# A change to a kernel

A Trainium2 kernel in raw Bass. Each change is traced through the code before it is run; then its result is given, and at the end why.

## The inputs

From the reference program:

~~~python
kernel_name = 'mk_xattn_seq_d2_seqx_r4_2d4f19'
~~~

The reference program's inputs, by name, type and shape:

~~~text
x: float32 [16, 100, 512]
ctx_2048: float32 [16, 361, 512]
mask_Bx1xSxS2_ff0: float32 [16, 1, 100, 361]
mask_BxS2_bf1: bool [16, 361]
L0_xattn_Wq: float32 [512, 512]
L0_xattn_bq: float32 [512]
L0_xattn_Wk: float32 [512, 128]
L0_xattn_bk: float32 [128]
L0_xattn_Wv: float32 [512, 128]
L0_xattn_bv: float32 [128]
L0_xattn_Wo: float32 [512, 512]
L0_xattn_bo: float32 [512]
L0_xattn_gamma: float32 [512]
L0_xattn_beta: float32 [512]
L1_xattn_Wq: float32 [512, 512]
L1_xattn_Wk: float32 [512, 512]
L1_xattn_Wv: float32 [512, 512]
L1_xattn_Wo: float32 [512, 512]
L1_xattn_ln_gamma: float32 [512]
L1_xattn_ln_beta: float32 [512]
L1_xattn_gate: float32 [1]
~~~

## The kernel

This version passes the check below. Parts that the changes do not touch are left out, as marked.

~~~python
from contextlib import ExitStack
import concourse.bass as bass
from concourse import mybir
F32 = mybir.dt.float32
F32R = mybir.dt.float32r
U8 = mybir.dt.uint8
ALU = mybir.AluOpType
ACT = mybir.ActivationFunctionType
P = 128
BIG = 3.0e38
def wait_from(engine, semaphore, count):
    if not isinstance(count, int) or count > 0:
        engine.wait_ge(semaphore, count)
def two_layer_cross_attention(nc, x_rows, x_cols, ctx_rows, ctx_cols, mask0, mask1,
                              wq0, wk0, wv0, wo0, wq1, wk1, wv1, wo1, columns, rows, identity, repeat, out):
    NB, T, D = x_rows.shape
    S = ctx_rows.shape[1]
    C = D // P
    KVH, HD0 = 8, 16
    GR = D // (KVH * HD0)
    HD1 = 32
    SC = 3
    SP = -(-S // SC)
    SE = S + (S & 1)
    SW = 364
    PW = (SC - 1) * SP + P
    NH = 48
    HALF = 8
    NHALF = NH // HALF
    NJ = 4
    NPAIR, L0P = NH // 2, 16
    ACT_OUTS, DVE_OUTS = 16, 8
    NPR = 6
# ... lines 34 to 36 left out
    with ExitStack() as ctx:
        def sb(name, shape, dt=F32):
            return ctx.enter_context(nc.sbuf_tensor(name, shape, dt))
        def sem(name):
            return ctx.enter_context(nc.semaphore(name))
        WQ0 = sb("WQ0", [P, C, D])
        WO0 = sb("WO0", [P, C, D])
        WQ1 = sb("WQ1", [P, C, D])
        WO1 = sb("WO1", [P, C, D])
# ... lines 46 to 49 left out
        COLS = sb("COLS", [P, GR + 1 + 2 * C])
        BQ0, BK0, G1, B1 = (COLS[:, 0:GR], COLS[:, GR:GR + 1], COLS[:, GR + 1:GR + 1 + C],
                            COLS[:, GR + 1 + C:GR + 1 + 2 * C])
        ROWS = sb("ROWS", [P, P + 3 * D + 1])
        BV0, BO0, G0, B0 = (ROWS[:, 0:P], ROWS[:, P:P + D], ROWS[:, P + D:P + 2 * D], ROWS[:, P + 2 * D:P + 3 * D])
        GT = ROWS[:, P + 3 * D:P + 3 * D + 1]
        ident = sb("ident", [P, P])
        mhalf = sb("mhalf", [P, SC])
        AT = sb("AT", [P, C, SW])
        TH, TL = sb("TH", [P, C, SW], F32R), sb("TL", [P, C, SW], F32R)
        CST, CMV, CVE, CRS = sb("CST", [P, SC, 6]), sb("CMV", [P, SC, 2]), sb("CVE", [P, SC]), sb("CRS", [P, SC])
        K1HL = sb("K1HL", [P, 2, 2, SW], F32R)
        K1F = sb("K1F", [P, SW])
        RSB, KB, VBC, GB, ONES = (sb("RSB", [P, SW]), sb("KB", [P, C]), sb("VBC", [P, C]), sb("GB", [P, D]),
                                  sb("ONES", [P, P]))
        K1S = sb("K1S", [P, NJ, C, SW], F32R)
        V1 = sb("V1", [P, SC, D])
        NAT = V1
        KHL = sb("KHL", [P, 2, SW], F32R)
        V0T = sb("V0T", [P, SC * SP])
        K0S = sb("K0S", [P, 4, SW], F32R)
        V0P = sb("V0P", [P, SC, KVH, 3 * HD0])
        XT = sb("XT", [P, C, T])
        QHL = sb("QHL", [P, 2, GR, T], F32R)
        Q1S = sb("Q1S", [P, NJ, C, T], F32R)
        RP = sb("RP", [P, 2, P], F32R)
        Q0S = sb("Q0S", [P, 4, GR, T], F32R)
        MK0, MU, MK1 = sb("MK0", [P, S]), sb("MU", [P, S], U8), sb("MK1", [P, S])
        PR = sb("PR", [P, NPR, PW])
        MN, SM = sb("MN", [P, NH]), sb("SM", [P, NH])
        PT = sb("PT", [P, 2, HALF, SC * T])
        DG = V0T
        V1_flat = V1[:, :, :].rearrange("p a b -> p (a b)")
        PT_flat = PT[:, :, :, :].rearrange("p a b c -> p (a b c)")
        WV1_AT = HALF * SC * T
        RSM = sb("RSM", [P, 16])
        SX = sb("SX", [P, C, P])
        RI = SX[:, :, :].rearrange("p a b -> p (a b)")
        OT = sb("OT", [P, C, T])
        R0, Y = sb("R0", [P, D]), sb("Y", [P, D])
        YST, YMV, YVE, YRS = sb("YST", [P, 6]), sb("YMV", [P, 2]), sb("YVE", [P, 1]), sb("YRS", [P, 1])
        YT = OT
        WK1_raw = PT_flat[:, 0:C * D].rearrange("p (c n) -> p c n", c=C)
        WV1_raw = PT_flat[:, WV1_AT:WV1_AT + C * D].rearrange("p (c n) -> p c n", c=C)
        k_scr = nc.dram_tensor("k_scr", (2, 2, P // 2, SW), F32, kind="Internal").ap()
        k1_scr = nc.dram_tensor("k1_scr", (2, 2, P, 2, SW), F32, kind="Internal").ap()
        q_scr = nc.dram_tensor("q_scr", (2, P, GR * T), F32, kind="Internal").ap()
        SCO = ctx.enter_context(nc.psum_tensor("SCO", [P, 3, 512], F32))
        TP = ctx.enter_context(nc.psum_tensor("TP", [P, 2, 512], F32))
        OA = ctx.enter_context(nc.psum_tensor("OA", [P, 512], F32))
        PJ = ctx.enter_context(nc.psum_tensor("PJ", [P, 2, 512], F32))
        l_k0, l_v0, l_q1, l_k1, l_v1, l_o = (sem("l_k0"), sem("l_v0"), sem("l_q1"), sem("l_k1"), sem("l_v1"),
                                             sem("l_o"))
        l_sm, l_row, l_rp = sem("l_sm"), sem("l_row"), sem("l_rp")
        l_ct, l_nat, l_xt, l_xn = sem("l_ct"), sem("l_nat"), sem("l_xt"), sem("l_xn")
        l_mk0, l_mk1 = sem("l_mk0"), sem("l_mk1")
        kst, kld, qld = ([sem(f"{n}{par}") for par in range(2)] for n in ("kst", "kld", "qld"))
        k1st, k1ld = ([sem(f"{n}{half}") for half in range(2)] for n in ("k1st", "k1ld"))
        qst, ost, l_id = sem("qst"), sem("ost"), sem("l_id")
        rep_id, rep_mm, rep_act, rep_dve = sem("rep_id"), sem("rep_mm"), sem("rep_act"), sem("rep_dve")
        k0w_h, v0w_h, k1w_h, v1w_h = sem("k0w_h"), sem("v0w_h"), sem("k1w_h"), sem("v1w_h")
        k0w_l, v0w_l, k1w_l, v1w_l, w_q0 = sem("k0w_l"), sem("v0w_l"), sem("k1w_l"), sem("v1w_l"), sem("w_q0")
        gate_t, w_q0b, pad_zero, nat_zero = sem("gate_t"), sem("w_q0b"), sem("pad_zero"), sem("nat_zero")
        wk_g, wk_cm, wk_c, wv_g, wv_cm, wv_c = (sem("wk_g"), sem("wk_cm"), sem("wk_c"), sem("wv_g"), sem("wv_cm"),
                                                sem("wv_c"))
# ... lines 115 to 130 left out
        pv, sums_t, inv, attn = sem("pv"), sem("sums_t"), sem("inv"), sem("attn")
        xb, out0_mm, res, y_st, y_mv, y_ve, y_rs = (sem("xb"), sem("out0_mm"), sem("res"), sem("y_st"),
                                                    sem("y_mv"), sem("y_ve"), sem("y_rs"))
        y_n, y_ok, yt_mm, yt_ev = sem("y_n"), sem("y_ok"), sem("yt_mm"), sem("yt_ev")
        q1_mm, q1_h, q1_l, out1_mm, fin = sem("q1_mm"), sem("q1_h"), sem("q1_l"), sem("out1_mm"), sem("fin")
        met_dve, met_pool, met_sp = sem("met_dve"), sem("met_pool"), sem("met_sp")
        def spans(counts):
            ends = {}
            at = 0
            for k in sorted(counts):
                ends[k] = (at, at + counts[k])
                at += counts[k]
            return ends
# ... lines 144 to 154 left out
        REP_BANK = (SCO[:, 2, 0:C * T], TP[:, 0, 0:C * T], TP[:, 1, 0:C * T], SCO[:, 0, 0:C * T])
        def dve_copies(p):
            return p % 4 == 1 if p < L0P else p % 2 == 1
        def copied_out(b, p):
            done = sum(dve_copies(q) for q in range(p + 1))
            if dve_copies(p):
                return pt_dve, DVE_OUTS * b + done
            return pt_act, ACT_OUTS * b + p + 1 - done
        def head0(k):
            return k % 2, 2 * (k // 16) + k // 2 % 2, k // 8 % 2, k // 4 % 2
        def flat(w):
            return w[:, :, :].rearrange("p c n -> p (c n)")
        block = ctx.enter_context(nc.Block())
        @block.sync
        def _(sp):
            def load_ctx_cols(q):
                sp.dma_start(AT[:, :, 0:S], ctx_cols[q]).then_inc(l_ct, 16)
            def load_ctx_rows(q):
                full = (SC - 1) * SP
                sp.dma_start(NAT[0:SP, 0:SC - 1, :],
                             ctx_rows[q, 0:full, :].rearrange("(c p) d -> p c d", p=SP)).then_inc(l_nat, 16)
                sp.dma_start(NAT[0:S - full, SC - 1, :], ctx_rows[q, full:S, :]).then_inc(l_nat, 16)
# ... lines 177 to 200 left out
            def store_keys1(b, m):
                sp.wait_ge(k1_h, 4 * b + m + 1)
                sp.wait_ge(k1_l, 4 * b + m + 1)
                dst = k1_scr[:, m // 2, :, m % 2, :].rearrange("h p s -> p h s")
                sp.dma_start(dst, K1HL[:, m % 2, :, :].bitcast(F32)).then_inc(k1st[m // 2], 16)
            def load_keys1(b, half):
                sp.wait_ge(k1st[half], 32 * b + 32)
                for term in range(4):
                    src = k1_scr[term % 2, half].rearrange("(j d) m f -> d j (m f)", d=HD1)
                    dst = K1S[32 * term:32 * term + 32, :, 2 * half:2 * half + 2, :].bitcast(F32)
                    sp.dma_start(dst.rearrange("d j m s -> d j (m s)"), src).then_inc(k1ld[half], 16)
            sp.dma_start(V1_flat[:, 0:C * P], wk0.rearrange("p c n -> p (c n)")).then_inc(l_k0, 16)
            load_ctx_cols(0)
# ... lines 214 to 222 left out
            sp.dma_start(ROWS[:, :], rows.partition_broadcast(P)).then_inc(l_row, 16)
            sp.dma_start(ident[:, :], identity).then_inc(l_id, 16)
            sp.dma_start(MK0[0:T, :], mask0[0]).then_inc(l_mk0, 16)
            sp.dma_start(PT_flat[:, WV1_AT:WV1_AT + C * D], wv1.rearrange("p c n -> p (c n)")).then_inc(l_v1, 16)
            sp.dma_start(SX[:, 0:2, :], repeat).then_inc(l_rp, 16)
            spread_heads0(0)
            sp.dma_start(MU[0:T, :], mask1[0].partition_broadcast(T)).then_inc(l_mk1, 16)
            sp.dma_start(R0[0:T, :], x_rows[0]).then_inc(l_xn, 16)
            for G in range(2):
                for j in range(NJ):
# ... lines 233 to 241 left out
            def batch(b, first):
                wait_from(sp, scored, NH * b - 8)
                load_keys1(b, 0)
                sp.wait_ge(q0_mm, b + 1)
                sp.dma_start(XT[:, :, :], x_cols[b + 1]).then_inc(l_xt, 16)
                sp.wait_ge(ct_l, b + 1)
                sp.wait_ge(ct_l2, 2 * b + 2)
                load_ctx_cols(b + 1)
                sp.wait_ge(mk1_a, b + 1)
                sp.sem_inc(met_sp, 1)
                sp.dma_start(MU[0:T, :], mask1[b + 1].partition_broadcast(T)).then_inc(l_mk1, 16)
                wait_from(sp, pv, NHALF * b)
                sp.wait_ge(c_st, 3 * b + 3)
                load_ctx_rows(b + 1)
                store_keys1(b, 2)
                store_keys1(b, 3)
                load_keys1(b, 1)
                if not first:
                    sp.wait_ge(fin, b)
                    sp.dma_start(out[b - 1], R0[0:T, :]).then_inc(ost, 16)
                    sp.wait_ge(ost, 16 * b)
                    sp.dma_start(R0[0:T, :], x_rows[b]).then_inc(l_xn, 16)
                sp.wait_ge(shifted, NH * b + 32)
                sp.dma_start(MK0[0:T, :], mask0[b + 1]).then_inc(l_mk0, 16)
                spread_heads0(b + 1)
                store_keys1(b + 1, 0)
                store_keys1(b + 1, 1)
# ... lines 269 to 276 left out
            sp.wait_ge(fin, NB - 1)
            sp.dma_start(out[NB - 2], R0[0:T, :]).then_inc(ost, 16)
            sp.wait_ge(ost, 16 * (NB - 1))
            sp.dma_start(R0[0:T, :], x_rows[NB - 1]).then_inc(l_xn, 16)
            sp.wait_ge(fin, NB)
            sp.dma_start(out[NB - 1], R0[0:T, :]).then_inc(ost, 16)
            sp.wait_ge(ost, 16 * NB)
        @block.tensor
        def _(pe):
            def mm3(dst, wh, wl, xh, xl, start, stop):
                pe.matmul(dst, wh, xh, start=start, stop=False)
                pe.matmul(dst, wl, xh, start=False, stop=False)
                return pe.matmul(dst, wh, xl, start=False, stop=stop)
            def mm3_step(term, dst, wh, wl, xh, xl, start, stop):
                w, x = ((wh, xh), (wl, xh), (wh, xl))[term]
                return pe.matmul(dst, w, x, start=start and term == 0, stop=stop and term == 2)
            def keys0(steps=range(3 * C)):
                for i in steps:
                    c, term = divmod(i, 3)
                    last = mm3_step(term, SCO[:, 1, 0:SW], WK0h[:, c, :], WK0l[:, c, :], TH[:, c, :], TL[:, c, :],
                                    c == 0, c == C - 1)
                    if i == 3 * C - 1:
                        last.then_inc(k0_mm, 1)
            def queries0(steps=range(GR * C)):
                for i in steps:
                    g, c = divmod(i, C)
                    last = pe.matmul(PJ[:, 1, g * T:(g + 1) * T], WQ0[:, c, g * P:(g + 1) * P],
                                     XT[:, c, :], start=c == 0, stop=c == C - 1)
                    if i == GR * C - 1:
                        last.then_inc(q0_mm, 1)
            def values0(bank=PJ[:, 1, :], steps=range(3 * C)):
                for i in steps:
                    c, term = divmod(i, 3)
                    last = mm3_step(term, bank[:, 0:SW], WV0h[:, c, :], WV0l[:, c, :], TH[:, c, :], TL[:, c, :],
                                    c == 0, c == C - 1)
                    if i == 3 * C - 1:
                        last.then_inc(v0_mm, 1)
            def values0_transposed(q, bank=PJ[:, 1, :]):
                pe.wait_ge(v0_t, q + 1)
                for c in range(SC):
                    last = pe.transpose(bank[0:SP, c * P:(c + 1) * P], V0T[:, c * SP:(c + 1) * SP], ident[:, :])
                last.then_inc(v0_tr, 1)
            def score(b, k):
                dst = SCO[0:T, k % 3, 0:SE]
                if k < 32:
                    G, j, gh, gl = head0(k)
                    pe.matmul(dst, Q0S[64 * G:64 * G + 64, j, 2 * gh + gl, :], K0S[64 * G:64 * G + 64, j, 0:SE],
                              start=True, stop=True).then_inc(scored, 1)
                else:
                    m, j = (k - 32) // 4, k % 4
                    pe.matmul(dst, Q1S[:, j, m, :], K1S[:, j, m, 0:SE], start=True, stop=True).then_inc(scored, 1)
            def transpose_probs(b, p):
                pe.wait_ge(prob, NH * b + 2 * p + 2)
                if p > 0:
                    pe.wait_ge(*copied_out(b, p - 1))
                elif not isinstance(b, int) or b > 0:
                    pe.wait_ge(*copied_out(b - 1, NPAIR - 1))
                for k in (2 * p, 2 * p + 1):
                    for c in range(SC):
                        last = pe.transpose(TP[:, k % 2, c * T:(c + 1) * T], PR[0:T, k % NPR, c * SP:c * SP + P],
                                            ident[0:T, 0:T])
                last.then_inc(pt_mm, 1)
            def out_half(b, h, parts):
# ... lines 340 to 346 left out
                    for j in range(NJ):
                        if h < 4:
                            jh, gh = divmod(h, 2)
                            head = 4 * (j % 2) + 2 * jh + j // 2
                            lhs = V0P[0:SP, c, head, (HD0, 0)[gh]:(HD0, 0)[gh] + 32]
                            rhs = PT[0:SP, h % 2, :, c * T:(c + 1) * T].rearrange("p (a j) t -> p a j t", j=NJ)[:, :, j, :]
                            last = pe.matmul(OA[32 * j:32 * j + 32, 0:2 * T], lhs, rhs,
                                             start=gh == 0 and c == 0, stop=gh == 1 and c == SC - 1)
                        else:
                            m = 2 * (h - 4) + ml
                            head = 4 * m + j
                            last = pe.matmul(OA[32 * j:32 * j + 32, m * T:(m + 1) * T],
                                             V1[0:SP, c, head * HD1:(head + 1) * HD1],
                                             PT[0:SP, h % 2, 4 * ml + j, c * T:(c + 1) * T],
                                             start=c == 0, stop=c == SC - 1)
                    if part == (2 if h < 4 else 5):
                        last.then_inc(pv, 1)
            def sums_transposed(b, u):
                dst = OA[:, 2 * T:4 * T] if u < 2 else PJ[:, 1, :]
                pe.wait_ge(sums_x, 3 * b + u + 1)
                for m in range(2 if u < 2 else C):
                    last = pe.transpose(dst[:, m * T:(m + 1) * T], SX[0:T, m, :], ident[0:T, 0:T])
                last.then_inc(sums_t, 1)
            def out0(b):
                for c in range(C):
                    last = pe.matmul(SCO[0:T, 2, :], OT[:, c, :], WO0[:, c, :], start=c == 0, stop=c == C - 1)
                last.then_inc(out0_mm, 1)
            def out1(b, steps):
                for i in steps:
                    half, c = divmod(i, C)
                    cols = slice(half * (D // 2), (half + 1) * (D // 2))
                    last = pe.matmul(PJ[0:T, 1, cols], OT[:, c, :], WO1[:, c, cols], start=c == 0, stop=c == C - 1)
                    if i == 2 * C - 1:
                        last.then_inc(out1_mm, 1)
            def rstd_rows(q):
                pe.wait_ge(dg, q + 1)
                pe.matmul(OA[:, 0:SC * SP], ONES[0:SP, :], DG[0:SP, :], start=True, stop=True).then_inc(rs_mm, 1)
            def keys1(q, i):
                m, c, term = i // (3 * C), i // 3 % C, i % 3
                cols = slice(m * P, (m + 1) * P)
                last = mm3_step(term, PJ[:, K1_BANK[m], 0:SW], WK1h[:, c, cols], WK1l[:, c, cols], TH[:, c, :],
                                TL[:, c, :], c == 0, c == C - 1)
                if i % (3 * C) == 3 * C - 1:
                    last.then_inc(k1_mm, 1)
            V1_BANK = (PJ[0:SP, 0, :], PJ[0:SP, 1, :], PJ[0:SP, 0, :])
            def values1(b, steps):
                for i in steps:
                    s, c, term = i // (3 * C), i // 3 % C, i % 3
                    rows = slice(s * SP, (s + 1) * SP)
                    last = mm3_step(term, V1_BANK[s], TH[:, c, rows], TL[:, c, rows], WV1h[:, c, :], WV1l[:, c, :],
                                    c == 0, c == C - 1)
                    if i % (3 * C) == 3 * C - 1:
                        last.then_inc(v1_mm, 1)
                    elif s == SC - 1 and term == 2:
                        last.then_inc(th_free, 1)
# ... lines 402 to 411 left out
            pe.wait_ge(v0w_l, 1)
            values0(SCO[:, 2, :])
            pe.wait_ge(l_id, 16)
            values0_transposed(0, SCO[:, 2, :])
            rstd_rows(0)
            pe.wait_ge(l_k1, 16)
# ... lines 418 to 423 left out
            for c in range(C):
                last = pe.matmul(SCO[:, 0, :], ONES[:, :], WQ1[:, c, :], start=c == 0, stop=c == C - 1)
            last.then_inc(wk_cm, 1)
            pe.wait_ge(l_v1, 16)
# ... lines 428 to 434 left out
            for c in range(C):
                last = pe.matmul(SCO[:, 1, :], ONES[:, :], WO1[:, c, :], start=c == 0, stop=c == C - 1)
            last.then_inc(wv_cm, 1)
            pe.wait_ge(k1w_l, 1)
# ... lines 439 to 448 left out
            def keys1_steps(b, p):
                for i in range(*K1_STEPS.get(p, (0, 0))):
                    if i == 9 * C:
                        pe.wait_ge(k1_f, 4 * b + 2)
                    keys1(b, i)
# ... lines 454 to 467 left out
            def batch(b, first, more):
# ... lines 469 to 503 left out
                    queries0(range(4))
                transpose_probs(b, 14)
                if more:
                    queries0(range(4, 10))
                transpose_probs(b, 15)
                if more:
                    queries0(range(10, 16))
                out_half(b, 3, range(3))
                sums_transposed(b, 1)
                if more:
                    pe.wait_ge(prob, NH * b + 32)
                    pe.wait_ge(ct_l2, 2 * b + 4)
                    keys0(range(6))
                pe.wait_ge(attn, 3 * b + 2)
                if first:
                    pe.wait_ge(l_o, 160)
                    pe.wait_ge(rep_id, 1)
                out0(b)
                if more:
                    pe.wait_ge(ct_h2, b + 2)
                    pe.wait_ge(ct_l, b + 2)
                    keys0(range(6, 12))
                    pe.wait_ge(q0_l, 4 * b + 8)
                    values0()
                pe.wait_ge(y_ok, b + 1)
                for c in range(C):
                    last = pe.transpose(SCO[:, 0, c * T:(c + 1) * T], Y[0:T, c * P:(c + 1) * P], ident[0:T, 0:T])
                last.then_inc(yt_mm, 1)
                if more:
                    pe.wait_ge(v1_ev, 3 * b + 3)
                    for i in range(3):
                        keys1(b + 1, i)
                    pe.wait_ge(k0_l, b + 2)
                pe.wait_ge(yt_ev, b + 1)
                for m in range(C):
                    for c in range(C):
                        last = pe.matmul(SCO[:, 1, m * T:(m + 1) * T], WQ1[:, c, m * P:(m + 1) * P], YT[:, c, :],
                                         start=c == 0, stop=c == C - 1)
                last.then_inc(q1_mm, 1)
                if more:
                    for i in range(3, 9):
                        keys1(b + 1, i)
                pe.wait_ge(q1_h, b + 1)
                pe.wait_ge(q1_l, b + 1)
                for j in range(NJ):
                    r = slice(32 * j, 32 * j + 32)
                    for hl in range(2):
                        last = pe.matmul(REP_BANK[j], RP[r, hl, :], QHL[r, hl, :, :].rearrange("p m t -> p (m t)"),
                                         start=hl == 0, stop=hl == 1)
                    last.then_inc(rep_mm, 1)
                if more:
                    values0_transposed(b + 1)
                    for i in range(9, K1_CHAIN):
                        keys1(b + 1, i)
                for p in range(L0P, NPAIR):
                    if p == 16:
                        pe.wait_ge(rep_act, 2 * b + 2)
                        pe.wait_ge(rep_dve, 2 * b + 2)
                        pe.wait_ge(k1ld[0], 64 * b + 64)
                    elif p == 20:
                        pe.wait_ge(k1ld[1], 64 * b + 64)
# ... lines 565 to 603 left out
        def _(dve):
            def split_ctx(q, c):
                dve.wait_ge(l_ct, 16 * q + 16)
                dve.tensor_copy(TH[:, c, :], AT[:, c, :]).then_inc(ct_h, 1)
                dve.wait_ge(ct_h, 2 * q + c + 1)
                dve.tensor_tensor(TL[:, c, :], AT[:, c, :], TH[:, c, :].bitcast(F32), ALU.subtract).then_inc(ct_l2, 1)
            def split_ctx_high(q):
                dve.wait_ge(l_ct, 16 * q + 16)
                dve.tensor_copy(TH[:, 2:4, :], AT[:, 2:4, :]).then_inc(ct_h2, 1)
            def keys0_low(q):
                dve.wait_ge(k0_h, q + 1)
                dve.scalar_tensor_tensor(out=KHL[:, 1, :], in0=SCO[:, 1, 0:SW], scalar=BK0[:, 0:1],
                                         in1=KHL[:, 0, :].bitcast(F32), op0=ALU.add, op1=ALU.subtract)\
                    .then_inc(k0_l, 1)
            def queries0_low(q):
                for g in range(GR):
                    dve.wait_ge(q0_h, 4 * q + 4)
                    dve.scalar_tensor_tensor(out=QHL[:, 1, g, :], in0=PJ[:, 1, g * T:(g + 1) * T],
                                             scalar=BQ0[:, g:g + 1], in1=QHL[:, 0, g, :].bitcast(F32),
                                             op0=ALU.add, op1=ALU.subtract).then_inc(q0_l, 1)
            def values0(q, bank=PJ[:, 1, :]):
                dve.wait_ge(v0_tr, q + 1)
                dve.tensor_tensor(V0P[0:SP, :, :, HD0:2 * HD0],
                                  bank[0:SP, 0:SC * P].rearrange("p (s h d) -> p s h d", s=SC, h=KVH),
                                  BV0[0:SP, :].rearrange("p (h d) -> p h d", h=KVH).unsqueeze(1)
                                  .to_broadcast([SP, SC, KVH, HD0]), ALU.add)\
                    .then_inc(v0_ev, 1)
            def ctx_stats(q, s):
                if s == 0:
                    dve.wait_ge(l_nat, 32 * q + 32)
                dve.bn_stats(CST[0:SP, s, :], NAT[0:SP, s, :]).then_inc(c_st, 1)
            def ctx_mean(q):
                dve.wait_ge(c_st, 3 * q + 3)
                wait_from(dve, c_ve, q)
                dve.sem_inc(met_dve, 1)
                for s in range(SC):
                    dve.bn_aggr(CMV[0:SP, s, :], CST[0:SP, s, :]).then_inc(c_mv, 1)
            def keys1_scaled(b, m):
                dve.wait_ge(k1_mm, 4 * b + m + 1)
                wait_from(dve, k1_l, 4 * b + m)
                if m == 0:
                    dve.wait_ge(rs_ev, b + 1)
                dve.tensor_tensor(K1F[:, :], PJ[:, K1_BANK[m], 0:SW], RSB[:, :], ALU.mult).then_inc(k1_f, 1)
            def shift(b, k):
                dve.wait_ge(scored, NH * b + k + 1)
                dve.sem_inc(met_dve, 1)
                bank = SCO[0:T, k % 3, 0:S]
                mask, scale = (MK0, -1.0) if k < 32 else (MK1, -SCALE1)
                dve.tensor_tensor_reduce(out=bank, in0=bank, in1=mask[0:T, :], scale=scale, scalar=3.4e38,
                                         op0=ALU.add, op1=ALU.min, accum_out=MN[0:T, k:k + 1]).then_inc(shifted, 1)
            def probs_out(b, p):
                dve.wait_ge(pt_mm, NPAIR * b + p + 1)
                h = p // 4
                if p == 1 and isinstance(b, int) and b == 0:
                    dve.wait_ge(k1w_l, 1)
                if p == 5 and isinstance(b, int) and b == 0:
                    dve.wait_ge(v1w_l, 1)
                if p % 4 == 1:
                    wait_from(dve, pv, NHALF * b + h - 1)
                dve.tensor_copy(PT[0:SP, h % 2, 2 * (p % 4):2 * (p % 4) + 2, :], TP[0:SP, :, 0:SC * T]).then_inc(pt_dve, 1)
# ... lines 664 to 677 left out
            def unit_outputs(b, u):
                dve.wait_ge(pv, NHALF * b + 2 * u + 2)
                dve.wait_ge(inv, 3 * b + u + 1)
                n = 2 * T if u < 2 else C * T
                dst = OT[:, 2 * u:2 * u + 2, :] if u < 2 else OT[:, :, :]
                dve.tensor_tensor(dst.rearrange("p c t -> p (c t)"), OA[:, 0:n], RI[:, 0:n], ALU.mult)\
                    .then_inc(attn, 1)
            def result(b):
                dve.wait_ge(gate_t, 1)
                dve.wait_ge(out1_mm, b + 1)
                dve.wait_ge(y_b, b + 1)
                dve.scalar_tensor_tensor(out=R0[0:T, :], in0=PJ[0:T, 1, :], scalar=GT[0:T, 0:1], in1=Y[0:T, :],
                                         op0=ALU.mult, op1=ALU.add).then_inc(fin, 1)
            dve.memset(AT[:, :, S:SW], 0.0).then_inc(pad_zero, 1)
            dve.memset(V1[:, SC - 1, :], 0.0).then_inc(nat_zero, 1)
# ... lines 693 to 714 left out
            for c in range(C):
                dve.scalar_tensor_tensor(out=WK1_raw[:, c, :], in0=SCO[:, 0, :], scalar=-1.0 / D,
                                         in1=WQ1[:, c, :], op0=ALU.mult, op1=ALU.add)\
                    .then_inc(wk_c, 1)
            dve.wait_ge(k1w_h, 1)
            dve.tensor_tensor(flat(WK1l), PT_flat[:, 0:C * D], flat(WK1h).bitcast(F32), ALU.subtract)\
                .then_inc(k1w_l, 1)
            dve.wait_ge(pool_zero, 3)
            dve.wait_ge(l_row, 16)
            values0(0, SCO[:, 2, :])
            dve.wait_ge(wv_cm, 1)
            dve.wait_ge(kb_mm, 2)
            for c in range(C):
                dve.scalar_tensor_tensor(out=WV1_raw[:, c, :], in0=SCO[:, 1, :], scalar=-1.0 / D,
                                         in1=WO1[:, c, :], op0=ALU.mult, op1=ALU.add)\
                    .then_inc(wv_c, 1)
            dve.wait_ge(l_rp, 16)
# ... lines 732 to 734 left out
            def batch(b, first, more):
# ... lines 736 to 755 left out
                        result(b - 1)
                    if p == 9:
                        repeat_sums(b, 0)
                    if p == 13:
                        unit_outputs(b, 0)
                    if more and p == 9:
                        ctx_stats(b + 1, 0)
                    if more and p == 10:
                        ctx_stats(b + 1, 1)
                        ctx_stats(b + 1, 2)
                    if more and p == 11:
                        ctx_mean(b + 1)
                probs_out(b, 13)
                if more:
                    dve.wait_ge(v1_mm, 3 * b + 3)
                    split_ctx_high(b + 1)
                repeat_sums(b, 1)
                if more:
                    for c in range(2):
                        dve.wait_ge(th_free, 3 * b + c + 1)
                        split_ctx(b + 1, c)
                unit_outputs(b, 1)
                if more:
                    queries0_low(b + 1)
                dve.wait_ge(out0_mm, b + 1)
                dve.wait_ge(xb, b + 1)
                dve.tensor_tensor(R0[0:T, :], SCO[0:T, 2, :], R0[0:T, :], ALU.add).then_inc(res, 1)
                dve.wait_ge(res, b + 1)
                dve.bn_stats(YST[0:T, :], R0[0:T, :]).then_inc(y_st, 1)
                dve.wait_ge(y_st, b + 1)
                dve.sem_inc(met_dve, 1)
                dve.bn_aggr(YMV[0:T, :], YST[0:T, :]).then_inc(y_mv, 1)
                dve.wait_ge(y_mv, b + 1)
                dve.sem_inc(met_dve, 1)
                dve.tensor_scalar(YVE[0:T, :], YMV[0:T, 1:2], EPS0, None, ALU.add).then_inc(y_ve, 1)
                dve.scalar_tensor_tensor(out=Y[0:T, :], in0=R0[0:T, :], scalar=YMV[0:T, 0:1], in1=G0[0:T, :],
                                         op0=ALU.subtract, op1=ALU.mult).then_inc(y_n, 1)
                dve.wait_ge(y_n, b + 1)
                dve.wait_ge(y_rs, b + 1)
                dve.scalar_tensor_tensor(out=Y[0:T, :], in0=Y[0:T, :], scalar=YRS[0:T, 0:1], in1=B0[0:T, :],
                                         op0=ALU.mult, op1=ALU.add).then_inc(y_ok, 1)
                if more:
                    keys0_low(b + 1)
                dve.wait_ge(q1_h, b + 1)
                dve.tensor_tensor(QHL[:, 1, :, :].rearrange("p m t -> p (m t)"), SCO[:, 1, 0:C * T],
                                  QHL[:, 0, :, :].bitcast(F32).rearrange("p m t -> p (m t)"), ALU.subtract)\
                    .then_inc(q1_l, 1)
                for j in (1, 3):
                    dve.wait_ge(rep_mm, 4 * b + j + 1)
                    dve.tensor_copy(Q1S[:, j, :, :].rearrange("p m t -> p (m t)"), REP_BANK[j]).then_inc(rep_dve, 1)
                dve.wait_ge(mk1_b, b + 1)
                for p in range(L0P, NPAIR):
                    if p in (20, 22):
                        probs_out(b, p - 3)
                    if more and p == 18:
                        keys1_scaled(b + 1, 0)
                    elif more and p == 21:
                        keys1_scaled(b + 1, 1)
                    for k in (2 * p, 2 * p + 1):
                        shift(b, k)
                    if more and p == 16:
                        values0(b + 1)
                    if first and p == 18:
                        dve.wait_ge(vb_ev, 1)
                        dve.wait_ge(inv, 2)
# ... lines 821 to 831 left out
        def _(act):
            def keys0_high(q):
                act.wait_ge(k0_mm, q + 1)
                act.activation(KHL[:, 0, :], SCO[:, 1, 0:SW], ACT.Identity, bias=BK0[:, 0:1]).then_inc(k0_h, 1)
            def values0_copied(q, bank=PJ[:, 1, :]):
                act.wait_ge(v0_mm, q + 1)
                wait_from(act, v0_tr, q)
                act.activation(V0T[:, :], bank[:, 0:SC * SP], ACT.Copy).then_inc(v0_t, 1)
            def queries0_high(q):
                act.wait_ge(q0_mm, q + 1)
                wait_from(act, rep_mm, 4 * q - 4)
                for g in range(GR):
                    act.activation(QHL[:, 0, g, :], PJ[:, 1, g * T:(g + 1) * T], ACT.Identity,
                                   bias=BQ0[:, g:g + 1]).then_inc(q0_h, 1)
            def exps(b, k):
                act.wait_ge(shifted, NH * b + k + 1)
                wait_from(act, pt_mm, NPAIR * b + k // 2 - 2)
                act.activation(PR[0:T, k % NPR, 0:S], SCO[0:T, k % 3, 0:S], ACT.Exp, bias=MN[0:T, k:k + 1],
                               scale=-1.0, accum_out=SM[0:T, k:k + 1]).then_inc(prob, 1)
            def probs_out(b, p):
                act.wait_ge(pt_mm, NPAIR * b + p + 1)
                h = p // 4
                if p == 0 and isinstance(b, int) and b == 0:
                    act.wait_ge(k1w_l, 1)
                if p == 4 and isinstance(b, int) and b == 0:
                    act.wait_ge(v1w_l, 1)
                if p % 4 == 0:
                    wait_from(act, pv, NHALF * b + h - 1)
                act.activation(PT[0:SP, h % 2, 2 * (p % 4):2 * (p % 4) + 2, :], TP[0:SP, :, 0:SC * T], ACT.Copy).then_inc(pt_act, 1)
            def unit_sums(b, u, width):
                act.wait_ge(sums_t, 3 * b + u + 1)
                src = OA[:, 2 * T:4 * T] if u < 2 else PJ[:, 1, 0:C * T]
                act.activation(RI[:, 0:width], src, ACT.Copy).then_inc(inv, 1)
            def values1(b, s, bank):
                act.wait_ge(v1_mm, 3 * b + s + 1)
                act.activation(V1[0:SP, s, :], bank, ACT.Copy, scale=CRS[0:SP, s:s + 1]).then_inc(v1_ev, 1)
            def keys1_high(b, m, first):
                act.wait_ge(k1_b, 4 * b + m + 1)
                if m >= 2:
                    act.wait_ge(k1st[0], 32 * b + 32)
                elif not first:
                    act.wait_ge(k1st[1], 32 * b)
                act.activation(K1HL[:, m % 2, 0, :], K1F[:, :], ACT.Copy).then_inc(k1_h, 1)
            def rstd_out(q):
                act.wait_ge(rs_mm, q + 1)
                wait_from(act, k1_f, 4 * q)
                act.activation(RSB[:, 0:SC * SP], OA[:, 0:SC * SP], ACT.Copy).then_inc(rs_ev, 1)
            act.wait_ge(l_k0, 16)
            act.activation(flat(WK0h), V1_flat[:, 0:C * P], ACT.Copy).then_inc(k0w_h, 1)
            act.wait_ge(l_sm, 16)
            act.activation(BQ0, BQ0, ACT.Copy, scale=SCALE0).then_inc(w_q0b, 1)
            act.wait_ge(l_q1, 16)
            act.activation(WQ0[:, :, :], WQ0[:, :, :], ACT.Copy, scale=SCALE0).then_inc(w_q0, 1)
            act.wait_ge(l_v0, 16)
            act.activation(flat(WV0h), V1_flat[:, C * P:2 * C * P], ACT.Copy).then_inc(v0w_h, 1)
            act.wait_ge(w_q0b, 1)
            keys0_high(0)
            queries0_high(0)
            act.wait_ge(l_k1, 16)
            for c in range(C):
                act.activation(WQ1[:, c, :], WK1_raw[:, c, :], ACT.Copy, scale=G1[:, c:c + 1])\
                    .then_inc(wk_g, 1)
            act.wait_ge(l_row, 16)
            act.activation(GT, GT, ACT.Tanh).then_inc(gate_t, 1)
            values0_copied(0, SCO[:, 2, :])
            act.wait_ge(l_v1, 16)
            for c in range(C):
                act.activation(WO1[:, c, :], WV1_raw[:, c, :], ACT.Copy, scale=G1[:, c:c + 1])\
                    .then_inc(wv_g, 1)
            act.wait_ge(kb_mm, 2)
            act.activation(KB[:, :], TP[:, 1, 0:C], ACT.Copy).then_inc(kb_ev, 1)
            act.activation(VBC[:, :], TP[:, 0, 0:C], ACT.Copy).then_inc(vb_ev, 1)
            act.wait_ge(wk_c, C)
            act.activation(flat(WK1h), PT_flat[:, 0:C * D], ACT.Copy).then_inc(k1w_h, 1)
            act.wait_ge(pad_zero, 3)
            rstd_out(0)
            act.wait_ge(wv_c, C)
            act.activation(flat(WV1h), PT_flat[:, WV1_AT:WV1_AT + C * D], ACT.Copy).then_inc(v1w_h, 1)
            keys1_high(0, 0, True)
            keys1_high(0, 1, True)
            def batch(b, first, more):
# ... lines 913 to 921 left out
                    elif p == 1 and not first:
                        probs_out(b - 1, NPAIR - 2)
                    if p == 6 and not first:
                        unit_sums(b - 1, 2, C * T)
                    if p == 13:
                        unit_sums(b, 0, 2 * T)
                    if p == 2:
                        keys1_high(b, 2, first)
                    elif p == 5:
                        keys1_high(b, 3, first)
                    elif p == 11:
                        if more:
                            act.wait_ge(c_st, 3 * b + 6)
                        values1(b, 0, PJ[0:SP, 0, :])
                    elif p == 14:
                        values1(b, 1, PJ[0:SP, 1, :])
                probs_out(b, 14)
                values1(b, 2, PJ[0:SP, 0, :])
                probs_out(b, 15)
                if more:
                    queries0_high(b + 1)
                unit_sums(b, 1, 2 * T)
                if more:
                    keys0_high(b + 1)
                act.wait_ge(yt_mm, b + 1)
                act.activation(YT[:, :, :].rearrange("p c t -> p (c t)"), SCO[:, 0, 0:C * T], ACT.Copy)\
                    .then_inc(yt_ev, 1)
                if more:
                    values0_copied(b + 1)
                act.wait_ge(q1_mm, b + 1)
                act.wait_ge(qst, 16 * b + (32 if more else 16))
                act.activation(QHL[:, 0, :, :].rearrange("p m t -> p (m t)"), SCO[:, 1, 0:C * T], ACT.Copy)\
                    .then_inc(q1_h, 1)
                for j in (0, 2):
                    act.wait_ge(rep_mm, 4 * b + j + 1)
                    act.activation(Q1S[:, j, :, :].rearrange("p m t -> p (m t)"), REP_BANK[j], ACT.Copy)\
                        .then_inc(rep_act, 1)
                for p in range(L0P + 1, NPAIR):
                    exps(b, 2 * p - 2)
                    exps(b, 2 * p - 1)
                    if p in (19, 21, 23):
                        probs_out(b, p - 3)
                    if more and p == 17:
                        rstd_out(b + 1)
                    elif more and p == 19:
                        keys1_high(b + 1, 0, False)
                    elif more and p == 22:
                        keys1_high(b + 1, 1, False)
                    if first and p == 21:
                        act.wait_ge(gb_mm, 1)
                        act.activation(GB[:, :], OA[:, :], ACT.Copy, scale=GT[:, 0:1]).then_inc(gb_ev, 1)
            batch(0, True, True)
            with act.Fori(1, NB - 1) as b:
# ... lines 975 to 981 left out
        def _(pool):
            def split_ctx_low(q):
                pool.wait_ge(ct_h2, q + 1)
                pool.tensor_tensor(TL[:, 2:4, :], AT[:, 2:4, :], TH[:, 2:4, :].bitcast(F32), ALU.subtract)\
                    .then_inc(ct_l, 1)
            def ctx_rstd(q):
                pool.wait_ge(c_mv, 3 * q + 3)
                pool.sem_inc(met_pool, 1)
                pool.tensor_scalar(CVE[0:SP, :], CMV[0:SP, :, 1], EPS1, None, ALU.add).then_inc(c_ve, 1)
                pool.wait_ge(c_ve, q + 1)
                pool.tensor_tensor(CRS[0:SP, :], CVE[0:SP, :], mhalf[0:SP, :], ALU.pow).then_inc(c_rs, 1)
            def rstd_diagonal(q):
                pool.wait_ge(c_rs, q + 1)
                pool.wait_ge(v0_tr, q + 1)
                pool.tensor_tensor(DG[0:SP, :].rearrange("p (s n) -> p s n", s=SC),
                                   ident[0:SP, 0:SP].unsqueeze(1).to_broadcast([SP, SC, SP]),
                                   CRS[0:SP, :].unsqueeze(2).to_broadcast([SP, SC, SP]), ALU.mult).then_inc(dg, 1)
            def keys1_low(b, m):
                pool.wait_ge(k1_f, 4 * b + m + 1)
                pool.tensor_tensor(K1F[:, :], K1F[:, :], KB[:, m:m + 1].to_broadcast([P, SW]), ALU.add)\
                    .then_inc(k1_b, 1)
                pool.wait_ge(k1_h, 4 * b + m + 1)
                pool.tensor_tensor(K1HL[:, m % 2, 1, :], K1F[:, :], K1HL[:, m % 2, 0, :].bitcast(F32),
                                   ALU.subtract).then_inc(k1_l, 1)
            pool.memset(V0P[:, :, :, :], 0.0).then_inc(pool_zero, 1)
            pool.memset(mhalf[:, :], -0.5).then_inc(pool_zero, 1)
# ... lines 1008 to 1017 left out
            pool.wait_ge(v1w_h, 1)
            pool.tensor_tensor(flat(WV1l), PT_flat[:, WV1_AT:WV1_AT + C * D], flat(WV1h).bitcast(F32), ALU.subtract)\
                .then_inc(v1w_l, 1)
            def batch(b, more):
                keys1_low(b, 2)
                pool.wait_ge(l_mk1, 16 * b + 16)
                wait_from(pool, shifted, NH * b)
                pool.sem_inc(met_pool, 1)
                pool.tensor_scalar(MK1[0:T, :], MU[0:T, :], -1.0, BIG, ALU.add, ALU.mult).then_inc(mk1_a, 1)
                pool.wait_ge(mk1_a, b + 1)
                pool.sem_inc(met_pool, 1)
                pool.tensor_scalar(MK1[0:T, :], MK1[0:T, :], BIG, None, ALU.mult).then_inc(mk1_b, 1)
                keys1_low(b, 3)
                pool.wait_ge(l_xn, 16 * b + 16)
                pool.tensor_tensor(R0[0:T, :], R0[0:T, :], BO0[0:T, :], ALU.add).then_inc(xb, 1)
                if more:
                    split_ctx_low(b + 1)
                    pool.wait_ge(v1_ev, 3 * b + 3)
                    ctx_rstd(b + 1)
                pool.wait_ge(y_ve, b + 1)
                pool.tensor_tensor(YRS[0:T, :], YVE[0:T, :], mhalf[0:T, 0:1], ALU.pow).then_inc(y_rs, 1)
                if more:
                    rstd_diagonal(b + 1)
                    keys1_low(b + 1, 0)
                    keys1_low(b + 1, 1)
                pool.wait_ge(yt_mm, b + 1)
                pool.wait_ge(gb_ev, 1)
                pool.tensor_tensor(Y[0:T, :], Y[0:T, :], GB[0:T, :], ALU.add).then_inc(y_b, 1)
            batch(0, True)
            with pool.Fori(1, NB - 1) as b:
                batch(b, True)
            batch(NB - 1, False)
def kernel(**inputs):
    import numpy as np
    import concourse.bacc as bacc
    from concourse.bass_utils import run_bass_kernel_spmd
    a = {k: np.asarray(v) for k, v in inputs.items()}
    D, C, KVH, HD, GR = 512, 4, 8, 16, 4
    def chunked(w):
        return w.reshape(C, 128, -1).transpose(1, 0, 2)
    wq0 = a["L0_xattn_Wq"].reshape(D, 2, 4, GR, HD).transpose(0, 3, 1, 4, 2).reshape(D, D)
    wk0 = a["L0_xattn_Wk"].reshape(D, 2, 4, HD).transpose(0, 1, 3, 2).reshape(D, KVH * HD)
    wo0 = a["L0_xattn_Wo"].reshape(2, 4, 2, 2, HD, D).transpose(1, 2, 4, 0, 3, 5).reshape(128, C, D)
    bq0 = a["L0_xattn_bq"].reshape(2, 4, GR, HD).transpose(0, 3, 1, 2).reshape(128, GR)
    bk0 = a["L0_xattn_bk"].reshape(2, 4, HD).transpose(0, 2, 1).reshape(128, 1)
    repeat = np.zeros((4, 32, 2, 4, 32), np.float32)
    for r in range(4):
        repeat[:, range(32), r // 2, r, range(32)] = 1.0
    repeat = repeat.reshape(128, 2, 128)
    x, c = a["x"], a["ctx_2048"]
# ... lines 1068 to 1086 left out
    args = [nc.dram_tensor(k, v.shape, mybir.dt.from_np(v.dtype), kind="ExternalInput").ap() for k, v in arrays.items()]
    out = nc.dram_tensor("out", x.shape, mybir.dt.float32, kind="ExternalOutput").ap()
# ... lines 1089 to 1092 left out
~~~

## The check

Each version is built for the chip and then run in the instruction-level simulator with its race detector on. The run must end, and the outputs must be finite and agree with the reference within bounds. A version can fail by a data race, a semaphore race, a deadlock, NaN or inf, wrong values, a read of memory that it has not written, or a refusal by the build. The simulator fills memory that was never written with NaN and refuses most reads of bytes that still belong to an earlier tile.

## Change 1, to the kernel above

~~~diff
--- before.py
+++ after.py
@@ -87,7 +87,7 @@
         RI = SX[:, :, :].rearrange("p a b -> p (a b)")
         OT = sb("OT", [P, C, T])
         R0, Y = sb("R0", [P, D]), sb("Y", [P, D])
-        YST, YMV, YVE, YRS = sb("YST", [P, 6]), sb("YMV", [P, 2]), sb("YVE", [P, 1]), sb("YRS", [P, 1])
+        YST, YMV, YVE, YRS = sb("YST", [P, 2, 6]), sb("YMV", [P, 2]), sb("YVE", [P, 1]), sb("YRS", [P, 1])
         YT = OT
         WK1_raw = PT_flat[:, 0:C * D].rearrange("p (c n) -> p c n", c=C)
         WV1_raw = PT_flat[:, WV1_AT:WV1_AT + C * D].rearrange("p (c n) -> p c n", c=C)
@@ -368,9 +368,11 @@
                     last = pe.transpose(dst[:, m * T:(m + 1) * T], SX[0:T, m, :], ident[0:T, 0:T])
                 last.then_inc(sums_t, 1)
             def out0(b):
-                for c in range(C):
-                    last = pe.matmul(SCO[0:T, 2, :], OT[:, c, :], WO0[:, c, :], start=c == 0, stop=c == C - 1)
-                last.then_inc(out0_mm, 1)
+                for half in range(2):
+                    cols = slice(half * (D // 2), (half + 1) * (D // 2))
+                    for c in range(C):
+                        last = pe.matmul(SCO[0:T, 2, cols], OT[:, c, :], WO0[:, c, cols], start=c == 0, stop=c == C - 1)
+                    last.then_inc(out0_mm, 1)
             def out1(b, steps):
                 for i in steps:
                     half, c = divmod(i, C)
@@ -525,18 +527,22 @@
                     keys0(range(6, 12))
                     pe.wait_ge(q0_l, 4 * b + 8)
                     values0()
-                pe.wait_ge(y_ok, b + 1)
                 for c in range(C):
+                    if c % 2 == 0:
+                        pe.wait_ge(y_ok, 2 * b + c // 2 + 1)
                     last = pe.transpose(SCO[:, 0, c * T:(c + 1) * T], Y[0:T, c * P:(c + 1) * P], ident[0:T, 0:T])
-                last.then_inc(yt_mm, 1)
+                    if c % 2 == 1:
+                        last.then_inc(yt_mm, 1)
                 if more:
                     pe.wait_ge(v1_ev, 3 * b + 3)
                     for i in range(3):
                         keys1(b + 1, i)
                     pe.wait_ge(k0_l, b + 2)
-                pe.wait_ge(yt_ev, b + 1)
+                pe.wait_ge(yt_ev, 2 * b + 1)
                 for m in range(C):
                     for c in range(C):
+                        if m == 0 and c == 2:
+                            pe.wait_ge(yt_ev, 2 * b + 2)
                         last = pe.matmul(SCO[:, 1, m * T:(m + 1) * T], WQ1[:, c, m * P:(m + 1) * P], YT[:, c, :],
                                          start=c == 0, stop=c == C - 1)
                 last.then_inc(q1_mm, 1)
@@ -777,23 +783,29 @@
                 unit_outputs(b, 1)
                 if more:
                     queries0_low(b + 1)
-                dve.wait_ge(out0_mm, b + 1)
                 dve.wait_ge(xb, b + 1)
-                dve.tensor_tensor(R0[0:T, :], SCO[0:T, 2, :], R0[0:T, :], ALU.add).then_inc(res, 1)
-                dve.wait_ge(res, b + 1)
-                dve.bn_stats(YST[0:T, :], R0[0:T, :]).then_inc(y_st, 1)
-                dve.wait_ge(y_st, b + 1)
+                for half in range(2):
+                    cols = slice(half * (D // 2), (half + 1) * (D // 2))
+                    dve.wait_ge(out0_mm, 2 * b + half + 1)
+                    dve.tensor_tensor(R0[0:T, cols], SCO[0:T, 2, cols], R0[0:T, cols], ALU.add).then_inc(res, 1)
+                    dve.wait_ge(res, 2 * b + half + 1)
+                    dve.bn_stats(YST[0:T, half, :], R0[0:T, cols]).then_inc(y_st, 1)
+                dve.wait_ge(y_st, 2 * b + 2)
                 dve.sem_inc(met_dve, 1)
-                dve.bn_aggr(YMV[0:T, :], YST[0:T, :]).then_inc(y_mv, 1)
+                dve.bn_aggr(YMV[0:T, :], YST[0:T, :, :]).then_inc(y_mv, 1)
                 dve.wait_ge(y_mv, b + 1)
                 dve.sem_inc(met_dve, 1)
                 dve.tensor_scalar(YVE[0:T, :], YMV[0:T, 1:2], EPS0, None, ALU.add).then_inc(y_ve, 1)
-                dve.scalar_tensor_tensor(out=Y[0:T, :], in0=R0[0:T, :], scalar=YMV[0:T, 0:1], in1=G0[0:T, :],
-                                         op0=ALU.subtract, op1=ALU.mult).then_inc(y_n, 1)
-                dve.wait_ge(y_n, b + 1)
+                for half in range(2):
+                    cols = slice(half * (D // 2), (half + 1) * (D // 2))
+                    dve.scalar_tensor_tensor(out=Y[0:T, cols], in0=R0[0:T, cols], scalar=YMV[0:T, 0:1],
+                                             in1=G0[0:T, cols], op0=ALU.subtract, op1=ALU.mult).then_inc(y_n, 1)
                 dve.wait_ge(y_rs, b + 1)
-                dve.scalar_tensor_tensor(out=Y[0:T, :], in0=Y[0:T, :], scalar=YRS[0:T, 0:1], in1=B0[0:T, :],
-                                         op0=ALU.mult, op1=ALU.add).then_inc(y_ok, 1)
+                for half in range(2):
+                    cols = slice(half * (D // 2), (half + 1) * (D // 2))
+                    dve.wait_ge(y_n, 2 * b + half + 1)
+                    dve.scalar_tensor_tensor(out=Y[0:T, cols], in0=Y[0:T, cols], scalar=YRS[0:T, 0:1],
+                                             in1=B0[0:T, cols], op0=ALU.mult, op1=ALU.add).then_inc(y_ok, 1)
                 if more:
                     keys0_low(b + 1)
                 dve.wait_ge(q1_h, b + 1)
@@ -943,9 +955,10 @@
                 unit_sums(b, 1, 2 * T)
                 if more:
                     keys0_high(b + 1)
-                act.wait_ge(yt_mm, b + 1)
-                act.activation(YT[:, :, :].rearrange("p c t -> p (c t)"), SCO[:, 0, 0:C * T], ACT.Copy)\
-                    .then_inc(yt_ev, 1)
+                for half in range(2):
+                    act.wait_ge(yt_mm, 2 * b + half + 1)
+                    act.activation(YT[:, 2 * half:2 * half + 2, :].rearrange("p c t -> p (c t)"),
+                                   SCO[:, 0, 2 * half * T:2 * half * T + 2 * T], ACT.Copy).then_inc(yt_ev, 1)
                 if more:
                     values0_copied(b + 1)
                 act.wait_ge(q1_mm, b + 1)
@@ -1040,7 +1053,7 @@
                     rstd_diagonal(b + 1)
                     keys1_low(b + 1, 0)
                     keys1_low(b + 1, 1)
-                pool.wait_ge(yt_mm, b + 1)
+                pool.wait_ge(yt_mm, 2 * b + 2)
                 pool.wait_ge(gb_ev, 1)
                 pool.tensor_tensor(Y[0:T, :], Y[0:T, :], GB[0:T, :], ALU.add).then_inc(y_b, 1)
             batch(0, True)
~~~

### Trace

1. Hunks in diff order.
 - `YST` goes from `[P, 6]` to `[P, 2, 6]`, 24 more bytes per partition.
 - `out0` splits SCO bank 2 into columns 0:256 and 256:512, with one `out0_mm` increment per half (2 per batch).
 - The PE transposes of Y into SCO bank 0 wait on `y_ok` per half and increment `yt_mm` per half. The q1 matmuls wait on `yt_ev` 2b+1, then 2b+2 at m=0, c=2.
 - DVE: residual add, `bn_stats`, normalisation and affine run per half. `res`, `y_st`, `y_n` and `y_ok` count 2 per batch; `y_mv`, `y_ve` and `y_rs` stay at 1.
 - ACT: the YT copy runs per half from SCO bank 0, with `yt_ev` 2 per batch.
 - Pool: the wait before `Y + GB` becomes `yt_mm` 2b+2.

2. Counts of `out0_mm`. Batch 0: PE raises it to 1 after four matmuls on columns 0:256, and to 2 after four on 256:512. DVE waits on 1, then 2. Batch 1 gives 3 and 4 against `2 * b + half + 1` = 3, 4. The last batch gives 2NB-1 and 2NB. All increments come from PE, whose matmuls complete in program order, so a wait can be met only by its own half. The counts hold.

3. Counts of `res`, `y_st`, `y_n`, `y_ok`. Batch 0: `res` 1 then 2, each waited on before the matching `bn_stats`. `y_st` reaches 2 before `bn_aggr`, which reads both records. `y_n` reaches 1 and 2, each waited on before its own affine half. `y_ok` reaches 1 and 2; PE waits on `2 * b + c // 2 + 1` = 1 at c=0 and 2 at c=2. Batch 1 gives 3 and 4 throughout. Nothing is missing.

4. Are the operands of the statistics right? `YST[0:T, half, :]` has 6 elements for each 256-column input, and both records are written before `YST[0:T, :, :]` is read. Two equal halves aggregate to the mean and variance of 512 columns. The `CST` code uses one record per row group, so it does not show the two-record form, and the Trainium skill does not describe `bn_aggr`. The record layout `[T, 2, 6]` is consecutive, with no unwritten element between records. The next batch rewrites YST only after `y_mv` of this batch has been waited on.

5. Y across engines. After `y_ok` 1, PE reads Y columns 0:256 while DVE writes 256:512. These are disjoint SBUF bytes. Pool rewrites all of Y only after `yt_mm` 2b+2, so both pairs of transposes have finished reading. Columns 0:256 for c=0,1 and 256:512 for c=2,3 match the halves. The previous `y_b` use is read by `result(b - 1)` on DVE; it comes earlier on the DVE queue, and DVE's own waits on the later DVE increments `res`, `y_st` and `y_mv`, all before the new Y write, cover it.

6. R0. `xb` is waited on once before the loop and covers both halves. Each half is read and written in place by one instruction. The Y computation reads R0 after both `res` waits. `result` rewrites R0 in a later batch step. No new unordered pair appears.

7. YT and q1. ACT raises `yt_ev` to 1 after `YT[:, 0:2, :]` and to 2 after `YT[:, 2:4, :]`. PE at m=0 reads c=0,1 after 2b+1, and c=2 after 2b+2; m=1..3 follow on the same queue. YT is OT: `out0(b)` read OT. ACT's first write to YT half 0 waits on `yt_mm` 2b+1, whose transpose stands after all of `out0` on PE. PE matmuls complete in order, so that reuse is ordered. The q1 destination is SCO bank 1, and ACT's second copy reads bank 0, so these two do not meet in a bank.

8. Does the second `start=True` in SCO bank 2 harm the first half? It clears the bank's written bits on the written quadrants, not the data. The first group is already closed at c=3 and nothing accumulates onto it again. The values in columns 0:256 stay. The same applies to the four transposes.

9. What orders PE's second half against DVE's first read? PE issues the first matmul of `SCO[0:T, 2, 256:512]` right after the fourth matmul on 0:256, with no wait between. DVE, past `dve.wait_ge(out0_mm, 2 * b + 1)`, runs `dve.tensor_tensor(R0[0:T, cols], SCO[0:T, 2, cols], ...)` on 0:256. The PE group of c=0..3 for half 1 writes the same 2 KiB bank on the same partitions 0:T. The bytes are disjoint: 0..1023 against 1024..2047. The Trainium skill's PSUM page says that a TensorE write and a VectorE read in one bank × quadrant collide even at disjoint columns, and asks for a semaphore guard by bank. The removed `dve.wait_ge(out0_mm, b + 1)` counted the whole bank and closed this. The replacement leaves four matmuls free: the wait for 2b+2 stands after the first add. `xb` comes from Pool's work on R0 and is not tied to PE's second half.

10. Could another line hold DVE back? Before the add stand `unit_outputs(b, 1)`, which feeds `attn` that PE waits on before `out0`, and `queries0_low(b + 1)`, tied to `q0_mm` and `q0_h`, both earlier work on PE and ACT. None depends on half 1. DVE can be waiting at 2b+1 when it arrives. With 256 fp32 columns per matmul, the overlap is likely in time too.

11. SCO bank 0. PE raises `yt_mm` to 2b+1 after c=1. ACT then reads `SCO[:, 0, 0:2*T]`, while PE's c=2,3 transposes write columns 2T:4T of the same bank. Those transposes wait only on `y_ok` 2b+2, a DVE increment with no relation to ACT's copy. This is a second same-bank pair, PE write with ACT read, without order.

12. Do the printed lines otherwise keep the bank guarded? `queries0_low` waits on `q0_h` 4q+4 before touching PJ bank 1, so ACT has left it; `keys0_low` waits on `k0_h`; `unit_outputs` waits on `inv`; `out1` writes two halves but increments only after both. Each is a whole-bank handover. The new halves are the only places in the printed lines that share a bank across engines. Parts of batch and `out_half` are left out and cannot be compared.

13. Deadlock: every new wait target is reached by an increment that does not depend on the waiter, as counted in steps 2, 3 and 7. The build: the operands are fp32, within one bank, and PSUM is read by DVE and ACT only, one PSUM input each.

14. Weighing. Values, counts and SBUF accesses hold. The first fault met is in batch 0: DVE's read of SCO bank 2 columns 0:256 against PE's writes to columns 256:512, followed by the ACT/PE pair in bank 0. The forecast is a PSUM bank conflict reported as a data race. What remains open is whether the check compares by bank or by bytes; by bytes alone the change would pass.

Verdict before the run: it fails with a data race (chance of passing: 23 in 100).

### Result

The version failed with a data race.

~~~text
PsumBankConflict: PSUM bank conflict (core 0): DVE READ(SCO) and the earlier PE WRITE(SCO) both use PSUM bank 2, partitions 0-31, and nothing orders them: the earlier instruction is PE instruction #378 and engine DVE is only synchronized with PE instructions through #374.
Prior Instruction I-824 :  PE Matmult out=[dt.float32@SCO_set+1280:[[1536, 100], [1, 256]]] in=[dt.float32@WO0_set+1792:[[2048, 128], [1, 256]], dt.float32@OT_set+300:[[400, 128], [1, 100]]] start_tensor_calc=False stop_tensor_calc=True tile_size=(128, 128) tile_position=(0, 0)  update:S[out0_mm]++1
Current Instruction I-2678 : DVE TensorTensor wait:S[out0_mm]>=1 out=[dt.float32@R0_set:[[512, 100], [1, 256]]] in=[dt.float32@SCO_set+1024:[[1536, 100], [1, 256]], dt.float32@R0_set:[[512, 100], [1, 256]]] op=AluOpType.add  update:S[res]++1
~~~

## Trying a fix

Steps 9 and 11 found it. PE #378 is the fourth matmul of half 1, at `SCO_set+1280`; DVE's add reads from `SCO_set+1024` after `out0_mm` >= 1, which covers PE only through #374. The ACT copy in bank 0 has the same slip. Both first readers need count `2 * b + 2`.

~~~diff
--- before.py
+++ after.py
@@ -787,5 +787,5 @@
                 for half in range(2):
                     cols = slice(half * (D // 2), (half + 1) * (D // 2))
-                    dve.wait_ge(out0_mm, 2 * b + half + 1)
+                    dve.wait_ge(out0_mm, 2 * b + 2)
                     dve.tensor_tensor(R0[0:T, cols], SCO[0:T, 2, cols], R0[0:T, cols], ALU.add).then_inc(res, 1)
                     dve.wait_ge(res, 2 * b + half + 1)
@@ -957,5 +957,5 @@
                     keys0_high(b + 1)
                 for half in range(2):
-                    act.wait_ge(yt_mm, 2 * b + half + 1)
+                    act.wait_ge(yt_mm, 2 * b + 2)
                     act.activation(YT[:, 2 * half:2 * half + 2, :].rearrange("p c t -> p (c t)"),
                                    SCO[:, 0, 2 * half * T:2 * half * T + 2 * T], ACT.Copy).then_inc(yt_ev, 1)
~~~

Both halves of each bank are now written before DVE or ACT reads either one, and PE reaches count 2b+2 without needing those readers, so no deadlock follows. The split matmuls, statistics, affine and YT copies stay, with unchanged totals. Remaining risks are the two-record `bn_aggr`, which the first run had not reached, and a left-out line that still uses an old count. Both look smaller than the closed fault, so a pass is likely. Chance of passing: 88 in 100.

The patched version passed the check.

The pass confirms the two-record `bn_aggr` and the new counts; the patched version was not run on a chip. The two waits cure the fault: each bank is complete before its reader starts. They give up the overlap of the first residual add with the second half of `out0`, and of the first `YT` copy with the last two transposes. The ACT wait was not tested alone. The deadlock argument above holds for each count and its own reader: `out0_mm` reaches 2b+2 without DVE's adds, but `yt_mm` reaches 2b+2 only after both `y_ok` increments, which follow those adds on DVE. That chain closes no circle, since neither the adds nor the affine halves wait for `yt_mm` of the same batch. No printed line needs a further mend.

## Why change 1 failed

The deciding rule, given by the message and by the Trainium skill on PSUM, goes by bank and 32-partition quadrant, not by bytes. The passing kernel was protected by one `out0_mm` increment after all 512 columns.

A chip would be harmed if the accesses overlapped. The skill reports that a TensorE write with a VectorE read raises `PSUM_COLLISION`, disjoint columns included, and that colliding reads mostly return wrong data. This kernel on a chip: not run.

The trace in hindsight. The forecast was right. Step 9 decided it, and step 10 rightly found no other printed line holding DVE back.

The result settles the doubt of step 14: the check compares by bank, not by bytes.

The second pair, in step 11, follows from the same rule but was not reached by the message. The patched version orders it as well, by the wait for `yt_mm` 2b+2 before ACT's first copy.

Step 4 left the two-record `bn_aggr` to reasoning alone; the patched version keeps that form and passes. Step 12 named left-out lines that it could not compare.

To carry over. When a PSUM result is handed over in halves so that a reader can start early, check that the half still being written lies in another bank or quadrant; disjoint columns of one bank do not suffice.
